# A change to a kernel

A Trainium2 kernel in raw Bass. Each change is traced through the code before it is run; then its result is given, and at the end why.

## The inputs

From the reference program:

~~~python
kernel_name = 'mk_decoder_postln_d1_seqx_r8_7aa371'
~~~

The reference program's inputs, by name, type and shape:

~~~text
x: float32 [2, 256, 256]
ctx_512: float32 [2, 512, 64]
L0_attn_Wq_down: float32 [64, 256]
L0_attn_bq_down: float32 [64]
L0_attn_Wkv_down: float32 [64, 256]
L0_attn_bkv_down: float32 [64]
L0_attn_Wq_up: float32 [128, 64]
L0_attn_bq_up: float32 [128]
L0_attn_Wk_up: float32 [128, 64]
L0_attn_bk_up: float32 [128]
L0_attn_Wv_up: float32 [256, 64]
L0_attn_bv_up: float32 [256]
L0_attn_Wo: float32 [256, 256]
L0_attn_bo: float32 [256]
L0_xattn_Wq: float32 [2048, 256]
L0_xattn_w_kc_q: float32 [16, 128, 192]
L0_xattn_w_kc_kv: float32 [16, 128, 64]
L0_xattn_W_qr: float32 [16, 192, 64]
L0_xattn_W_kr: float32 [16, 64, 64]
L0_xattn_Wo: float32 [256, 2048]
L0_ffn_gate: float32 [8, 256]
L0_ffn_expert_bias: float32 [8]
L0_ffn_w1: float32 [8, 128, 256]
L0_ffn_w2: float32 [8, 256, 128]
L0_ffn_w3: float32 [8, 128, 256]
L0_ffn_shared_w1: float32 [128, 256]
L0_ffn_shared_w2: float32 [256, 128]
L0_ffn_shared_w3: float32 [128, 256]
~~~

## The kernel

This version passes the check below. Parts that the changes do not touch are left out, as marked.

~~~python
from contextlib import ExitStack
import concourse.bass as bass
from concourse import mybir
F32 = mybir.dt.float32
F32R = mybir.dt.float32r
BF16 = mybir.dt.bfloat16
ACT = mybir.ActivationFunctionType
ALU = mybir.AluOpType
AX = mybir.AxisListType
P = 128
D = 256
T = 512
NT = T // P
SEQ = 256
NH = 16
HD = 16
NQUAD = NH // 4
NPAIR = NH // 2
LK = 512
DC = 64
NKC = LK // P
NE = 8
EPS = 1e-5
KROWS = 3 * HD
NUNIT = 2 * NPAIR
NGRP = 2 * NQUAD
ALAG = 3
LAG = 2
NQ = 2 * LAG + 1
def decoder_layer(nc, x, ctx, Wq_down, bq_down, Wkv_down, bkv_down, Wq_up, bq_up, Wk_up, bk_up, Wv_up,
# ... lines 31 to 33 left out
    with stack:
        def sb(name, shape, dt=F32, scope=stack):
            return scope.enter_context(nc.sbuf_tensor(name, shape, dt))
        def sem(name):
            return stack.enter_context(nc.semaphore(name))
# ... lines 39 to 50 left out
        probs = sb("probs", [P, 2, NKC, 512])
# ... lines 52 to 61 left out
        M_sb = sb("M_sb", [P, 2, NPAIR, P])
        U_sb = sb("U_sb", [P, NPAIR, D])
        kv_dup = sb("kv_dup", [P, 2 * NKC, 2, DC])
        KA = sb("KA", [P, 2 * LK], F32R)
        KB = sb("KB", [DC + 4, 2 * LK], F32R)
# ... lines 67 to 92 left out
        wqr1 = sb("wqr1", [P, NPAIR, DC], scope=early)
# ... lines 94 to 98 left out
        wkrT = sb("wkrT", [P, NPAIR, P], scope=early)
        WoP_nat = sb("WoP_nat", [P, 2, NH, 32], scope=early)
        kv_scope = ExitStack()
        kv_raw = sb("kv_raw", [P, 2 * NKC, DC], scope=kv_scope)
        kvc_sb = sb("kvc_sb", [P, NKC, DC], scope=kv_scope)
        kvs_sb = sb("kvs_sb", [P, NKC, DC], scope=kv_scope)
        kv_tmp = sb("kv_tmp", [P, 2 * NKC, DC], scope=kv_scope)
        kv_scope.close()
        QS = sb("QS", [P, NPAIR, T], F32R, scope=early)
        KS = sb("KS", [P, NPAIR, T], F32R, scope=early)
        wkr = sb("wkr", [P, NPAIR, P], scope=early)
# ... lines 110 to 115 left out
        ctxn = sb("ctxn", [P, NPAIR, T], scope=late)
# ... lines 117 to 125 left out
        QA = sb("QA", [P, NQ, 2, SEQ], F32R, scope=late)
        QB = sb("QB", [DC + 4, NQ, 2, SEQ], F32R, scope=late)
# ... lines 128 to 143 left out
        before = sb("before", [P, NE, NE], scope=late)
# ... lines 145 to 187 left out
        hi_sb = sem("hi_sb")
        lo_sb = sem("lo_sb")
        scratch_w = [sem(f"scratch_w{h}") for h in range(2)]
        stack_ld = [sem(f"stack_ld{h}") for h in range(2)]
        max_ps = sem("max_ps")
        max_sb = sem("max_sb")
        mhi_sb = sem("mhi_sb")
        msplit_sb = sem("msplit_sb")
        mT_ps = sem("mT_ps")
        mT_sb = sem("mT_sb")
        m_ld = [sem(f"m_ld{i}") for i in range(NGRP)]
        exp_ps = sem("exp_ps")
        exp_sb = sem("exp_sb")
        pv_done = sem("pv_done")
        ct_sb = sem("ct_sb")
        sum_ps = sem("sum_ps")
        sums_sb = sem("sums_sb")
        rcp_sb = sem("rcp_sb")
        cn_sb = sem("cn_sb")
        C_ps = sem("C_ps")
        C_out = sem("C_out")
        D_ps = sem("D_ps")
        D_out = sem("D_out")
        M_ps = sem("M_ps")
        M_out = sem("M_out")
        WoT_ps = sem("WoT_ps")
        WoT_out = sem("WoT_out")
        U_ps = sem("U_ps")
        U_out = sem("U_out")
        kv_rot = sem("kv_rot")
        kvT_ps = sem("kvT_ps")
        kvT_sb = sem("kvT_sb")
        kvT_lo = sem("kvT_lo")
        xbo = sem("xbo")
        proj_ps = [sem(f"proj_ps{k}") for k in range(2)]
        r_sb = [sem(f"r_sb{k}") for k in range(3)]
        st_sb = [sem(f"st_sb{k}") for k in range(3)]
        mv_sb = [sem(f"mv_sb{k}") for k in range(3)]
        ve_sb = [sem(f"ve_sb{k}") for k in range(3)]
        rstd_sb = [sem(f"rstd_sb{k}") for k in range(3)]
        norm_sb = [sem(f"norm_sb{k}") for k in range(3)]
        nT_ps = [sem(f"nT_ps{k}") for k in range(2)]
        nT_sb = [sem(f"nT_sb{k}") for k in range(2)]
# ... lines 231 to 236 stand in the diff
        xmsplit_sb = sem("xmsplit_sb")
        xmT_ps = sem("xmT_ps")
        xm_sb = sem("xm_sb")
        xexp_ps = sem("xexp_ps")
        xexp_sb = sem("xexp_sb")
        xadd_sb = sem("xadd_sb")
        xlast_sb = sem("xlast_sb")
        xsum_done = sem("xsum_done")
        xpv_done = sem("xpv_done")
        xrcp_sb = sem("xrcp_sb")
        ctxn_sb = sem("ctxn_sb")
        ld_moe = sem("ld_moe")
        ld_sh = sem("ld_sh")
        ew_ps = sem("ew_ps")
        ew_sb = sem("ew_sb")
        shw_ps = sem("shw_ps")
        shw_sb = sem("shw_sb")
        const2 = sem("const2")
        gate_ps = sem("gate_ps")
        gexp_sb = sem("gexp_sb")
        route = [sem(f"route{b}") for b in range(2)]
        xs_sb = sem("xs_sb")
        xeT_ps = sem("xeT_ps")
        xe_sb = sem("xe_sb")
        up_done = sem("up_done")
        sil_sb = sem("sil_sb")
        hid_sb = sem("hid_sb")
        down_done = sem("down_done")
        stored = sem("stored")
        scratch = nc.dram_tensor("head_scratch", [2, 2, NPAIR, 2 * HD, T], F32, kind="Internal").ap()
        block = stack.enter_context(nc.Block())
        x_rows = x.rearrange("b (u p) d -> p (b u) d", p=P)
        wo_view = xWo.rearrange("(c p) n -> p c n", p=P)
        @block.sync
        def _(sp):
            sp.dma_start(x_nat[:], x_rows).then_inc(ld_x, 16)
            sp.dma_start(wd_nat[0:DC, :], Wkv_down).then_inc(ld_down, 16)
            sp.dma_start(wd_nat[DC:P, :], Wq_down).then_inc(ld_down, 16)
            sp.dma_start(wu_nat[:, 0:DC], Wk_up).then_inc(ld_up, 16)
            sp.dma_start(wu_nat[:, DC:P], Wq_up).then_inc(ld_up, 16)
            sp.dma_start(wv_nat[:], Wv_up.rearrange("(c p) l -> p c l", p=P)).then_inc(ld_up, 16)
            bd = bkv_down.rearrange("(p a) -> p a", a=1)
            sp.dma_start(bias_d[0:DC, :], bd).then_inc(ld_bias, 16)
# ... lines 280 to 341 left out
            for i in range(NGRP):
# ... lines 343 to 347 left out
                for hh in range(4):
                    h = 4 * g + hh
                    r0 = 64 * (h % 2) + KROWS
                    sp.dma_start(QS[r0:r0 + 2, h // 2, b * SEQ:(b + 1) * SEQ].bitcast(F32),
                                 mT[2 * hh:2 * hh + 2, i % 2, :].bitcast(F32)).then_inc(m_ld[i], 16)
            sp.wait_ge(M_out, NPAIR)
            sp.wait_ge(U_out, NPAIR)
            sp.wait_ge(exp_sb, 4 * NGRP)
# ... lines 356 to 366 left out
        def _(pool):
# ... lines 368 to 376 left out
            g.memset(ones64[:], 1.0).then_inc(consts, 1)
            g.memset(eps_col[:], EPS).then_inc(consts, 1)
            g.memset(mhalf[:], -0.5).then_inc(consts, 1)
            g.memset(own_rows[:], 1.0).then_inc(mask_set, 1)
            pool.wait_ge(mask_set, 1)
            g.affine_select(out=own_rows[:], in_=own_rows[:], pattern=[[-2, 2]], compare_op=ALU.is_ge, fill=0.0,
                            base=0, channel_multiplier=1).then_inc(mask_set, 1)
            pool.wait_ge(mask_set, 2)
            g.affine_select(out=own_rows[:], in_=own_rows[:], pattern=[[2, 2]], compare_op=ALU.is_ge, fill=0.0,
                            base=1, channel_multiplier=-1).then_inc(mask_set, 1)
            g.tensor_copy(identb[:], ident[:]).then_inc(consts, 1)
            pool.wait_ge(ld_kv, 48)
            for b in range(2):
                bs = slice(NKC * b, NKC * b + NKC)
                H = DC // 2
                g.tensor_tensor(kv_tmp[:, bs, 0:H], kv_raw[:, bs, H:DC], kvs_sb[:, :, 0:H], ALU.mult).then_inc(kv_rot, 1)
                g.tensor_tensor(kv_tmp[:, bs, H:DC], kv_raw[:, bs, 0:H], kvs_sb[:, :, H:DC], ALU.mult).then_inc(kv_rot, 1)
                g.tensor_tensor(kv_dup[:, bs, 0, :], kv_raw[:, bs, :], kvc_sb[:], ALU.mult).then_inc(kv_rot, 1)
                pool.wait_ge(kv_rot, 5 * b + 3)
                g.tensor_tensor(kv_dup[:, bs, 0, :], kv_dup[:, bs, 0, :], kv_tmp[:, bs, :], ALU.add).then_inc(kv_rot, 1)
                pool.wait_ge(kv_rot, 5 * b + 4)
                g.tensor_copy(kv_dup[:, bs, 1, :], kv_dup[:, bs, 0, :]).then_inc(kv_rot, 1)
            g.memset(V1[:], 0.0).then_inc(v_init, 1)
            g.memset(WoP_nat[:], 0.0).then_inc(v_init, 1)
            pool.wait_ge(v_init, 2)
            g.memset(V1[:, :, :, HD:HD + 1], 1.0).then_inc(v_init, 1)
            pool.wait_ge(ld_wos, 16)
            for c in range(2):
                g.tensor_copy(WoP_nat[:, c, :, 0:HD],
                              wos_nat[:, c, :].rearrange("p (h r) -> p h r", r=HD)).then_inc(wop_pad, 1)
            g.memset(sel[:], 0.0).then_inc(consts, 1)
            pool.wait_ge(consts, 7)
            g.affine_select(out=sel[:].rearrange("p (g r) -> p g r", g=4), in_=sel[:].rearrange("p (g r) -> p g r", g=4),
                            pattern=[[-32, 4], [0, 32]], compare_op=ALU.not_equal, fill=1.0,
                            base=-HD, channel_multiplier=1).then_inc(consts, 1)
            pool.wait_ge(ld_bo, 16)
            pool.wait_ge(xT_ps, 2)
            for t in range(NT):
                g.tensor_tensor(x_nat[:, t, :], x_nat[:, t, :], bo_row[:], ALU.add).then_inc(xbo, 1)
            def reciprocal_root(k, t):
                pool.wait_ge(mv_sb[k], t + 1)
                g.tensor_tensor(rstd[:, k, t, 0:1], mv[:, k, t, 1:2], eps_col[:], ALU.add).then_inc(ve_sb[k], 1)
                pool.wait_ge(ve_sb[k], t + 1)
                g.tensor_tensor(rstd[:, k, t, 1:2], rstd[:, k, t, 0:1], mhalf[:], ALU.pow).then_inc(rstd_sb[k], 1)
# ... lines 421 to 429 stand in the diff
                pool.dma_start(w2n[:, c, :, :], w2[:, c * P:(c + 1) * P, :].rearrange("e p h -> p e h")).then_inc(ld_moe, 16)
            g.memset(before[:], 1.0).then_inc(const2, 1)
            pool.wait_ge(const2, 1)
            g.affine_select(out=before[:], in_=before[:], pattern=[[1, NE], [-1, NE]], compare_op=ALU.is_gt, fill=0.0,
                            base=0, channel_multiplier=0).then_inc(const2, 1)
            for n in range(NUNIT + LAG - 1):
                m = n - LAG
                if m >= 0:
                    s = m % 2
                    pool.wait_ge(xexp_sb, NKC * m + 2)
                    if m >= 2:
                        pool.wait_ge(xsum_done, m - 1)
                    g.tensor_tensor(psums[:, s, :], probs[:, s, 0, :], probs[:, s, 1, :], ALU.add).then_inc(xadd_sb, 1)
                    for kc in range(2, NKC):
# ... lines 444 to 454 stand in the diff
            for t in range(NT):
                reciprocal_root(2, t)
        STEPS = 5
        PRE = 5
        def up_bank(q):
            return 4 + q % 3
        def scaled_bank(q):
            return (6, 7)[q % 2] if q < NE else (7, 1)[q % 2]
        def v_bank(t):
            return (4, 0)[t // 2]
        def query_bank(n):
            return 5 if n == 1 else 6
        @block.tensor
        def _(pe):
            def bank(k):
                return ps[:, k, :]
            pe.wait_ge(consts, 2)
            pe.wait_ge(ld_x, 16)
            for c in range(2):
                for t in range(NT):
                    mm = pe.transpose(ps[:, c, t * P:(t + 1) * P], x_nat[:, t, c * P:(c + 1) * P], ident[:])
                mm.then_inc(xT_ps, 1)
            pe.wait_ge(ld_down, 32)
            for c in range(2):
                mm = pe.transpose(ps[:, 2, c * P:(c + 1) * P], wd_nat[:, c * P:(c + 1) * P], ident[:])
            mm.then_inc(wd_ps, 1)
            pe.wait_ge(ld_up, 48)
            pe.transpose(ps[:, 3, 0:P], wu_nat[:], ident[:])
            for c in range(2):
                mm = pe.transpose(ps[0:DC, 3, P + c * P:2 * P + c * P], wv_nat[:, c, :], ident[:])
            mm.then_inc(wu_ps, 1)
            pe.wait_ge(wd_sb, 1)
            pe.wait_ge(xT_act, 1)
            pe.wait_ge(xT_dve, 1)
            for c in range(2):
                mm = pe.matmul(bank(6), WdT[:, c, :], xT[:, c, :], start=(c == 0), stop=(c == 1))
            mm.then_inc(lat_ps, 1)
            pe.wait_ge(wu_sb, 2)
            pe.wait_ge(lat_sb, 1)
            for kq in range(2):
                rows = slice(DC * kq, DC * kq + DC)
                pe.matmul(bank(2 * kq), WuT[rows, :], lat[rows, :], start=True, stop=True).then_inc(up_ps, 1)
                for s in range(2):
# ... lines 498 to 524 left out
            def attn_maxT(i):
                pe.wait_ge(msplit_sb, i + 1)
                pe.wait_ge(WoT_out, sum(1 for k in range(min(PRE + 4 * i + 6, STEPS * NPAIR)) if k % STEPS == 1))
# ... lines 528 to 531 left out
            def attn_exp(i, j):
# ... lines 533 to 540 left out
                if n >= 2:
                    pe.wait_ge(exp_sb, n - 1)
                for kc in range(2):
                    mm = pe.matmul(ps[:, 2 + n % 2, kc * SEQ:(kc + 1) * SEQ],
                                   KS[r0:r0 + KROWS + 2, h // 2, b * SEQ + kc * P:b * SEQ + (kc + 1) * P],
                                   QS[r0:r0 + KROWS + 2, h // 2, b * SEQ:(b + 1) * SEQ], start=True, stop=True)
                mm.then_inc(exp_ps, 1)
            def attn_pv(i):
                b, g = i // NQUAD, i % NQUAD
                pe.wait_ge(exp_sb, 4 * i + 4)
                if i >= 1:
                    pe.wait_ge(sums_sb, i)
                for kc in range(2):
                    for hh in range(4):
                        mm = pe.matmul(ps[32 * hh:32 * hh + 32, 4, 0:SEQ], V1[:, 2 * b + kc, 4 * g + hh, :],
                                       probs[:, i % 2, hh, kc * SEQ:(kc + 1) * SEQ], start=(kc == 0), stop=(kc == 1),
                                       tile_position=(0, 32 * hh))
# ... lines 558 to 575 left out
            def context_T():
# ... lines 577 to 579 left out
                for j in range(2 * NKC):
                    mm = pe.transpose(ps[:, 1 + j // NKC, (j % NKC) * P:(j % NKC + 1) * P],
                                      kv_dup[:, j, :, :].rearrange("p s d -> p (s d)"), ident[:])
                mm.then_inc(kvT_ps, 1)
            def wkr_T():
# ... lines 585 to 588 left out
                for p in range(NPAIR):
# ... lines 590 to 612 left out
            def step_WoT(p):
# ... lines 614 to 617 left out
                if STEPS * p + 1 - PRE >= 6:
                    pe.wait_ge(mT_sb, min(NGRP, (STEPS * p - 1 - PRE) // 4))
# ... lines 620 to 655 left out
            for k in range(PRE):
                step(k)
            for i in range(NGRP + ALAG - 1):
                for j in range(4):
                    if i < NGRP:
                        attn_max(i, j)
                    if i == 2 and j == 0:
                        padded_wo_T()
                    if i >= ALAG:
                        attn_exp(i - ALAG, j)
                    if i >= ALAG + 2 and j == 0:
                        attn_sum(i - ALAG - 2)
                    if i >= ALAG + 1 and j == 2:
                        attn_pv(i - ALAG - 1)
                    if i == NGRP and j >= 2:
                        if j == 2:
                            pe.wait_ge(max_sb, 4 * NGRP)
                        attn_proj(j - 2, ps[:, j - 2, 0:D], range(NQUAD))
                    if i == NGRP + 1 and j >= 2:
                        normed_T(0, x1, j - 2, j - 2)
                    k = PRE + 4 * i + j
                    if k < STEPS * NPAIR:
                        step(k)
                    if 1 <= i <= NGRP and j == 1:
                        attn_maxT(i - 1)
            def query(n):
                b, p = n // NPAIR, n % NPAIR
                if n == 0:
                    pe.wait_ge(nT_sb[0], 2)
                    pe.wait_ge(D_out, NPAIR)
                    pe.wait_ge(M_out, NPAIR)
                if n == NPAIR:
                    pe.wait_ge(nT_sb[0], 4)
                if n >= 2:
                    pe.wait_ge(qlo_sb, 2 * n)
                if n >= 3:
                    pe.wait_ge(xm_sb, 2 * (n - 2))
                for c in range(2):
                    mm = pe.matmul(ps[:, query_bank(n), 0:SEQ], M_sb[:, c, p, :], x1T[:, c, b * SEQ:(b + 1) * SEQ], start=(c == 0), stop=(c == 1))
                mm.then_inc(q_ps, 1)
            def xmax(n, r):
                b = n // NPAIR
                hh, qt = r // 2, r % 2
# ... lines 699 to 704 stand in the diff
                    pe.wait_ge(xmax_sb, u - 1)
# ... lines 706 to 712 stand in the diff
                pe.wait_ge(qlo_sb, 2 * min(NUNIT, n + 3))
                if n >= 1:
                    pe.wait_ge(xm_sb, 2 * n)
                for qt in range(2):
                    mm = pe.transpose(ps[0:4, 6, qt * P:(qt + 1) * P],
                                      xmsplit[:, n % 4, qt, :, :].rearrange("p h s -> p (h s)"), ident[:])
                mm.then_inc(xmT_ps, 1)
            def xexp(n, kc):
                b = n // NPAIR
                u = NKC * n + kc
                s = n % NQ
                if kc == 0:
                    pe.wait_ge(xm_sb, 2 * n + 2)
                if u == 0:
                    pe.wait_ge(exp_sb, 4 * NGRP)
                if u >= 2:
                    pe.wait_ge(xexp_sb, u - 1)
                k0 = b * LK + kc * P
                o = bank(2 + u % 2)
                pe.matmul(o, KA[:, k0:k0 + P], QA[:, s, :, :], start=True, stop=False)
                pe.matmul(o, KB[:, k0:k0 + P], QB[:, s, :, :], start=False, stop=True).then_inc(xexp_ps, 1)
            def xsum(n):
                if n == NUNIT - 1:
                    pe.wait_ge(xlast_sb, NKC - 1)
                else:
                    pe.wait_ge(xadd_sb, 3 * n + 3)
                for hh in range(2):
                    mm = pe.matmul(ps[DC * hh:DC * hh + DC, 4 + n % 2, SEQ:2 * SEQ], ones64[:],
                                   psums[:, n % 2, hh * SEQ:(hh + 1) * SEQ], start=True, stop=True)
                mm.then_inc(xsum_done, 1)
            def xpv(n, kc):
                b = n // NPAIR
                pe.wait_ge(xexp_sb, NKC * n + kc + 1)
                if kc == 0 and n < 2:
                    pe.wait_ge(sums_sb, NGRP)
                if kc == 0 and n >= 2:
                    pe.wait_ge(ctxn_sb, n - 1)
                for hh in range(2):
                    mm = pe.matmul(ps[DC * hh:DC * hh + DC, 4 + n % 2, 0:SEQ], kv_dup[:, NKC * b + kc, 0, :],
                                   probs[:, n % 2, kc, hh * SEQ:(hh + 1) * SEQ], start=(kc == 0), stop=(kc == NKC - 1))
                if kc == NKC - 1:
                    mm.then_inc(xpv_done, 1)
            def expert_weights(e):
# ... lines 756 to 782 left out
            def out_proj(t, p):
                o = ps[:, 7, 0:SEQ] if t < 2 else ps[:, t - 2, 0:SEQ]
                pe.wait_ge(ctxn_sb, NPAIR * (t // 2) + p + 1)
# ... lines 786 to 789 left out
                if t >= 2 and p == 0:
                    pe.wait_ge(xmax_sb, 4 * NUNIT)
                mm = pe.matmul(o, ctxn[:, p, t * P:(t + 1) * P], U_sb[:, p, :], start=(p == 0), stop=(p == NPAIR - 1))
                if p == NPAIR - 1:
# ... lines 794 to 802 left out
            def scaled_T(b, e):
                q = NE * b + e
                if q == 0:
                    pe.wait_ge(xm_sb, 2 * NUNIT)
# ... lines 807 to 813 left out
                o = ps[:, scaled_bank(q), 0:SEQ].bitcast(BF16)
                for c in range(2):
                    for u in range(2):
                        mm = pe.transpose(o[:, c * SEQ + u * P:c * SEQ + (u + 1) * P], xs[:, e, u, c * P:(c + 1) * P], identb[:])
                mm.then_inc(xeT_ps, 1)
            def up(q):
                b, e = q // (NE + 1), q % (NE + 1) - 1
                if q < 2:
                    pe.wait_ge(ctxn_sb, NUNIT - 1 + q)
                if q == 2:
                    pe.wait_ge(xe_sb, NE - 1)
                if q >= 3:
                    pe.wait_ge(hid_sb, q - 2)
                if e >= 0:
                    pe.wait_ge(xe_sb, NE * b + e + 1)
                for w in range(2):
                    for c in range(2):
                        if e < 0:
                            lhsT, rhs = sw13T[:, w, c, :], x2T[:, c, b * SEQ:(b + 1) * SEQ]
                        else:
                            lhsT, rhs = w13T[:, e, w, c, :], xe[:, b, e, c, :]
                        mm = pe.matmul(ps[:, up_bank(q), w * SEQ:(w + 1) * SEQ], lhsT, rhs, start=(c == 0), stop=(c == 1))
                mm.then_inc(up_done, 1)
            def down(q):
                b, e = q // (NE + 1), q % (NE + 1) - 1
                pe.wait_ge(hid_sb, q + 1)
                if q == 0:
                    pe.wait_ge(xexp_sb, NKC * NUNIT)
                for u in range(2):
                    o = ps[:, 2 + b, u * D:(u + 1) * D]
                    if e < 0:
                        mm = pe.matmul(o, hsh[:, b, u * P:(u + 1) * P], sw2T[:], start=(u == 0), stop=False,
                                       skip_group_check=True)
                    else:
                        mm = pe.matmul(o, hid[:, q % 3, u * P:(u + 1) * P], w2T[:, e, :], start=False,
                                       stop=(e == NE - 1), skip_group_check=True)
                mm.then_inc(down_done, 1)
            query(0)
            query(1)
            for n in range(NUNIT + LAG + 1):
                for r in range(4):
                    if n == 0:
                        attn_exp(NGRP - 1, r)
                    if n < 3 and r == 0:
# ... lines 858 to 865 stand in the diff
                        attn_pv(NGRP - 2 + n)
                    if n in (3, 4) and r < 2:
                        if n == 3 and r == 0:
                            pe.wait_ge(mT_sb, NGRP)
                            pe.wait_ge(WoT_out, NPAIR)
                        if n == 4 and r == 0:
                            pe.wait_ge(r_sb[0], 3)
                        attn_proj(n - 1, ps[:, 7, 0:D], (2 * r, 2 * r + 1))
                    if n == 5 and r in (1, 3):
                        if r == 1:
                            pe.wait_ge(r_sb[0], NT)
                        else:
                            pe.wait_ge(nT_sb[0], 3)
                        normed_T(0, x1, 2 + r // 2, 7)
                    if n in (6, 7, 8, 9) and r % 2 == 0:
# ... lines 881 to 898 stand in the diff
                        out_proj(3, r)
                    if n == NUNIT + 1 and r >= 2:
                        out_proj(2, 2 + r)
                        out_proj(3, 2 + r)
                    if n >= NUNIT + 1:
                        scaled_T(0, 4 * (n - NUNIT - 1) + r)
                    if r == 1 and 1 <= n <= NUNIT:
                        xmaxT(n - 1)
# ... lines 907 to 912 stand in the diff
            up(0)
            out_proj(2, 7)
            out_proj(3, 7)
            up(1)
            up(2)
            down(0)
            up(3)
            normed_T(1, x2, 2, 0)
            normed_T(1, x2, 3, 1)
            down(1)
            up(4)
            down(2)
            gate_scores(1, bank(0))
            for q in range(5, NE + 2):
                up(q)
                down(q - 2)
            down(NE)
            for e in range(2):
                scaled_T(1, e)
            down(NE + 1)
            for e in range(NE):
                up(NE + 2 + e)
                if e + 2 < NE:
                    scaled_T(1, e + 2)
                if e >= 2:
                    down(NE + e)
            down(2 * NE)
            down(2 * NE + 1)
        @block.scalar
        def _(act):
            a = nc.scalar
            act.wait_ge(xT_ps, 1)
            a.activation(xT[:, 0, :], ps[:, 0, :], ACT.Copy).then_inc(xT_act, 1)
            act.wait_ge(wu_ps, 1)
            a.activation(WuT[:], ps[:, 3, 0:P], ACT.Copy).then_inc(wu_sb, 1)
            a.activation(WvT[:], ps[0:DC, 3, P:3 * P], ACT.Copy).then_inc(wu_sb, 1)
            act.wait_ge(lat_ps, 1)
            act.wait_ge(ld_bias, 8 * 16)
            a.activation(lat[:], ps[:, 6, :], ACT.Identity, bias=bias_d[:, 0:1]).then_inc(lat_sb, 1)
            for kq in range(2):
                act.wait_ge(up_ps, 2 * kq + 1)
                a.activation(dense[:, kq, 0, :], ps[:, 2 * kq, :], ACT.Identity,
                             bias=bias_u[:, 2 * kq:2 * kq + 1]).then_inc(half_sb, 1)
                act.wait_ge(half_sb, kq + 1)
# ... lines 957 to 960 left out
            def attn_exp(i, j):
# ... lines 962 to 965 left out
                a.activation(probs[:, i % 2, j, :], ps[:, 2 + n % 2, :], ACT.Exp, scale=0.25).then_inc(exp_sb, 1)
# ... lines 967 to 1002 left out
            def step(k):
# ... lines 1004 to 1008 left out
                if k == 1:
# ... lines 1010 to 1013 left out
                    a.activation(KB[0:DC, :], KA[0:DC, :].bitcast(F32), ACT.Copy).then_inc(kvT_sb, 1)
            for k in range(PRE):
                step(k)
            for i in range(NGRP + ALAG - 1):
                for j in range(4):
# ... lines 1019 to 1024 left out
                    if i == NGRP + 1 and j >= 2:
                        normed_T(0, x1T, j - 2, j - 2)
                    k = PRE + 4 * i + j
                    if k < STEPS * NPAIR:
                        step(k)
                    if 1 <= i <= NGRP and j == 1:
# ... lines 1031 to 1036 left out
            def query_hi(n):
                act.wait_ge(q_ps, n + 1)
                for rows in range(2):
                    for hh in range(2):
                        h = slice(DC * hh, DC * hh + DC)
                        o = h if rows == 0 else slice(DC * (1 - hh), DC * (1 - hh) + DC)
                        a.activation(QA[o, n % NQ, hh, :], ps[h, query_bank(n), 0:SEQ], ACT.Copy).then_inc(qhi_sb, 1)
            def xexp(n, kc):
                u = NKC * n + kc
                act.wait_ge(xexp_ps, u + 1)
                if kc == 0 and n >= 2:
                    act.wait_ge(xpv_done, n - 1)
                    act.wait_ge(xadd_sb, 3 * n - 3)
                a.activation(probs[:, n % 2, kc, :], ps[:, 2 + u % 2, :], ACT.Exp).then_inc(xexp_sb, 1)
# ... lines 1051 to 1057 left out
                if r < 2:
                    a.activation(sw13T[:, r].rearrange("p b c -> p (b c)"), ps[:, 7, 0:SEQ], ACT.Copy).then_inc(shw_sb, 1)
                elif r == 2:
                    a.activation(sw2T[:], ps[:, 7, 0:SEQ], ACT.Copy).then_inc(shw_sb, 1)
                else:
                    a.activation(gateT[:].rearrange("p a b -> p (a b)"), ps[:, 7, 0:2 * NE], ACT.Copy).then_inc(shw_sb, 1)
            def gate_exp(b, o):
                act.wait_ge(gate_ps, b + 1)
                a.activation(gexp[:, 2 * b:2 * b + 2].rearrange("p a b -> p (a b)"), o[:, 0:2 * NE], ACT.Exp,
                             scale=-1.0).then_inc(gexp_sb, 1)
            def scaled_T(q):
                act.wait_ge(xeT_ps, q + 1)
                a.activation(xe[:, q // NE, q % NE].rearrange("p c q -> p (c q)"),
                             ps[:, scaled_bank(q), 0:SEQ].bitcast(BF16), ACT.Copy).then_inc(xe_sb, 1)
            def silu(q):
                act.wait_ge(up_done, q + 1)
                if q >= 3:
                    act.wait_ge(hid_sb, q - 2)
                a.activation(sil[:, q % 3, :], ps[:, up_bank(q), 0:SEQ], ACT.Silu).then_inc(sil_sb, 1)
            def maxima_rows(n):
                act.wait_ge(xmT_ps, n + 1)
                for hh in range(2):
                    a.activation(QB[DC:DC + 4, n % NQ, hh, :], ps[0:4, 6, 0:SEQ], ACT.Copy,
                                 scale=own_rows[0:4, hh:hh + 1]).then_inc(xm_sb, 1)
            act.wait_ge(mask_set, 3)
            query_hi(0)
            query_hi(1)
            for n in range(NUNIT + LAG + 1):
                for r in range(4):
                    if LAG <= n < NUNIT + LAG:
                        xexp(n - LAG, r)
                    if n == 0:
                        attn_exp(NGRP - 1, r)
                    if n < 3 and r == 0:
                        attn_sums_out(NGRP - 3 + n)
                    if n < 2 and r == 2:
                        attn_ct(NGRP - 2 + n)
                    if n == 5 and r in (1, 3):
                        normed_T(0, x1T, 2 + r // 2, 7)
                    if r == 1 and 1 <= n <= NUNIT:
                        maxima_rows(n - 1)
                    if r == 3 and n + 2 < NUNIT:
                        query_hi(n + 2)
                    if n in (6, 7, 8, 9) and r % 2 == 0:
# ... lines 1102 to 1112 stand in the diff
            for q in range(4):
                silu(q)
            normed_T(1, x2T, 2, 0)
            normed_T(1, x2T, 3, 1)
            silu(4)
            gate_exp(1, ps[:, 0, :])
            for q in range(5, NE + 2):
                silu(q)
            scaled_T(NE)
            scaled_T(NE + 1)
            for e in range(NE):
                silu(NE + 2 + e)
                if e + 2 < NE:
                    scaled_T(NE + e + 2)
        @block.vector
        def _(dve):
            v = nc.vector
            v.memset(KS[:].bitcast(F32), 1.0).then_inc(ones_ready, 1)
            v.memset(KB[:].bitcast(F32), 1.0).then_inc(ones_ready, 1)
            dve.wait_ge(xT_ps, 2)
            v.tensor_copy(xT[:, 1, :], ps[:, 1, :]).then_inc(xT_dve, 1)
            dve.wait_ge(wd_ps, 1)
            v.tensor_copy(WdT[:].rearrange("p a b -> p (a b)"), ps[:, 2, 0:D]).then_inc(wd_sb, 1)
            dve.wait_ge(ld_bias, 8 * 16)
            dve.wait_ge(ld_rope, 32)
            for kq in range(2):
                dve.wait_ge(hi_sb, kq + 1)
                v.tensor_tensor(dlo[:, kq, 0, :], dense[:, kq, 0, :], dhi[:, kq, 0, :].bitcast(F32), ALU.subtract).then_inc(lo_sb, 1)
                dve.wait_ge(up_ps, 2 * kq + 2)
                if kq == 1:
                    dve.wait_ge(rot_sb, 1)
                v.scalar_tensor_tensor(out=rtmp[:, 0, :], in0=ps[:, 2 * kq + 1, :], scalar=bias_u[:, 2 * kq + 1:2 * kq + 2],
                                       in1=rs[:], op0=ALU.add, op1=ALU.mult).then_inc(rot_tmp, 1)
                v.tensor_tensor(rtmp[:, 1, :], dense[:, kq, 0, :], rc[:], ALU.mult).then_inc(rot_tmp, 1)
                dve.wait_ge(rot_tmp, 2 * kq + 2)
                v.tensor_tensor(dense[:, kq, 1, :], rtmp[:, 0, :], rtmp[:, 1, :], ALU.add).then_inc(rot_sb, 1)
            for kq in range(2):
                dve.wait_ge(hi_sb, 2 + kq + 1)
                v.tensor_tensor(dlo[:, kq, 1, :], dense[:, kq, 1, :], dhi[:, kq, 1, :].bitcast(F32), ALU.subtract).then_inc(lo_sb, 1)
            dve.wait_ge(v_ps, 1)
            dve.wait_ge(ld_bv, 16)
            dve.wait_ge(v_init, 3)
            for tt in range(2):
                for k in range(2):
# ... lines 1157 to 1186 left out
            for i in range(NGRP + ALAG - 1):
                if i == NGRP + 1:
                    for t in range(2):
                        norm_apply(0, t, x1)
                for j in range(4):
                    if i < NGRP:
# ... lines 1193 to 1205 left out
                if i < NGRP:
# ... lines 1207 to 1214 left out
                if i == NGRP:
# ... lines 1216 to 1218 left out
            def query_lo(n):
                for hh in range(2):
                    dve.wait_ge(qhi_sb, 4 * n + 4)
                    h = slice(DC * hh, DC * hh + DC)
                    v.tensor_tensor(QB[0:DC, n % NQ, hh, :], ps[h, query_bank(n), 0:SEQ], QA[h, n % NQ, hh, :].bitcast(F32),
                                    ALU.subtract).then_inc(qlo_sb, 1)
            def xmax(n, r):
                u = 4 * n + r
                hh, qt = r // 2, r % 2
                dve.wait_ge(xmax_ps, u + 1)
                v.tensor_reduce(xmneg[:, n % 4, qt, hh:hh + 1], ps[:, u % 2, :], AX.X, ALU.max,
# ... lines 1230 to 1239 left out
            def xrecip(n):
                dve.wait_ge(xsum_done, n + 1)
                dve.wait_ge(xpv_done, n + 1)
                if n >= 2:
                    dve.wait_ge(ctxn_sb, n - 1)
                v.reciprocal(xrcp[:, n % 2, :], ps[:, 4 + n % 2, SEQ:2 * SEQ]).then_inc(xrcp_sb, 1)
            def xnorm(n):
                b, p = n // NPAIR, n % NPAIR
                dve.wait_ge(xrcp_sb, n + 1)
                v.tensor_tensor(ctxn[:, p, b * SEQ:(b + 1) * SEQ], ps[:, 4 + n % 2, 0:SEQ], xrcp[:, n % 2, :],
                                ALU.mult).then_inc(ctxn_sb, 1)
            def routing(b):
                ts = slice(2 * b, 2 * b + 2)
                dve.wait_ge(gexp_sb, b + 1)
                if b == 0:
                    dve.wait_ge(ld_sh, 80)
                    dve.wait_ge(const2, 2)
                v.tensor_scalar(gsc[:, 0, ts], gexp[:, ts], 1.0, None, ALU.add).then_inc(route[b], 1)
                dve.wait_ge(route[b], 1)
                v.reciprocal(gsc[:, 1, ts], gsc[:, 0, ts]).then_inc(route[b], 1)
                dve.wait_ge(route[b], 2)
                v.tensor_tensor(gsc[:, 2, ts], gsc[:, 1, ts], ebias[:].unsqueeze(1).broadcast_to([P, 2, NE]), ALU.add).then_inc(route[b], 1)
                dve.wait_ge(route[b], 3)
                mine = gsc[:, 2, ts, :].unsqueeze(3).broadcast_to([P, 2, NE, NE])
                other = gsc[:, 2, ts, :].unsqueeze(2).broadcast_to([P, 2, NE, NE])
                v.tensor_tensor(cmp[:, ts, :, 1, :], other, mine, ALU.is_equal).then_inc(route[b], 1)
                v.tensor_tensor(cmp[:, ts, :, 0, :], other, mine, ALU.is_gt).then_inc(route[b], 1)
                dve.wait_ge(route[b], 4)
                v.tensor_tensor(cmp[:, ts, :, 1, :], cmp[:, ts, :, 1, :], before[:].unsqueeze(1).broadcast_to([P, 2, NE, NE]),
                                ALU.mult).then_inc(route[b], 1)
                dve.wait_ge(route[b], 6)
                v.tensor_reduce(gsc[:, 0, ts], cmp[:, ts].rearrange("p t e s j -> p t e (s j)"), AX.X, ALU.add).then_inc(route[b], 1)
                dve.wait_ge(route[b], 7)
                v.scalar_tensor_tensor(out=gsc[:, 3, ts], in0=gsc[:, 0, ts], scalar=1.5, in1=gsc[:, 1, ts], op0=ALU.is_lt,
                                       op1=ALU.mult).then_inc(route[b], 1)
            def scaled(b, e):
                if e == 0:
                    dve.wait_ge(route[b], 8)
                q = NE * b + e
                if b == 1:
                    dve.wait_ge(xeT_ps, e + 1)
                for u in range(2):
                    ins = v.tensor_scalar(xs[:, e, u, :], x2[:, 2 * b + u, :], gsc[:, 3, 2 * b + u, e:e + 1], None, ALU.mult)
                ins.then_inc(xs_sb, 1)
# ... lines 1284 to 1307 stand in the diff
                    attn_norm(NGRP - 3 + n)
                if n < NUNIT:
                    xmax(n, 3)
                    xmax_split(n)
                if n in (3, 4):
# ... lines 1313 to 1318 stand in the diff
                if n == NUNIT + 1:
                    for kc in range(1, NKC):
                        dve.wait_ge(xexp_sb, NKC * (NUNIT - 1) + kc + 1)
                        if kc == 1:
                            dve.wait_ge(xsum_done, NUNIT - 2)
                        else:
                            dve.wait_ge(xlast_sb, kc - 1)
                        s = (NUNIT - 1) % 2
                        v.tensor_tensor(psums[:, s, :], probs[:, s, 0, :] if kc == 1 else psums[:, s, :], probs[:, s, kc, :],
                                        ALU.add).then_inc(xlast_sb, 1)
            def hidden(q):
                dve.wait_ge(sil_sb, q + 1)
                b, e = q // (NE + 1), q % (NE + 1) - 1
                dst = hsh[:, b, :] if e < 0 else hid[:, q % 3, :]
                if q >= 3:
                    dve.wait_ge(down_done, q - 2)
                v.tensor_tensor(dst, sil[:, q % 3, :], ps[:, up_bank(q), SEQ:2 * SEQ], ALU.mult).then_inc(hid_sb, 1)
            hidden(0)
            for t in (2, 3):
                norm_stats(1, t, ps[:, t - 2, 0:D], x1)
            for t in (2, 3):
                norm_apply(1, t, x2)
            for q in range(1, 5):
                hidden(q)
            routing(1)
            for q in range(5, NE + 1):
                hidden(q)
            for e in range(4):
                scaled(1, e)
            hidden(NE + 1)
            for t in range(2):
                norm_stats(2, t, ps[:, 2, t * D:(t + 1) * D], x2)
            for e in range(NE):
                hidden(NE + 2 + e)
                if e + 4 < NE:
                    scaled(1, e + 4)
                if e == 1:
                    norm_apply(2, 0, y)
                    norm_apply(2, 1, y)
            for t in (2, 3):
                norm_stats(2, t, ps[:, 3, (t - 2) * D:(t - 1) * D], x2)
            for t in (2, 3):
                norm_apply(2, t, y)
_INS = ['x', 'ctx_512', 'L0_attn_Wq_down', 'L0_attn_bq_down', 'L0_attn_Wkv_down', 'L0_attn_bkv_down', 'L0_attn_Wq_up',
# ... lines 1363 to 1366 left out
def rotary_tables():
# ... lines 1368 to 1374 left out
    angle = (np.arange(LK, dtype=np.float32)[:, None] * inv[None, :]).astype(np.float32)
# ... lines 1376 to 1378 left out
    rows = lambda a: np.ascontiguousarray(a.reshape(NKC, P, DC).transpose(1, 0, 2))
# ... lines 1380 to 1394 left out
~~~

## The check

Each version is built for the chip and then run in the instruction-level simulator with its race detector on. The run must end, and the outputs must be finite and agree with the reference within bounds. A version can fail by a data race, a semaphore race, a deadlock, NaN or inf, wrong values, a read of memory that it has not written, or a refusal by the build. The simulator fills memory that was never written with NaN and refuses most reads of bytes that still belong to an earlier tile.

## Change 1, to the kernel above

~~~diff
--- before.py
+++ after.py
@@ -231,6 +231,7 @@
         q_ps = sem("q_ps")
         qhi_sb = sem("qhi_sb")
         qlo_sb = sem("qlo_sb")
+        qzero = sem("qzero")
         xmax_ps = sem("xmax_ps")
         xmax_sb = sem("xmax_sb")
         xmhi_sb = sem("xmhi_sb")
@@ -421,9 +422,15 @@
             pool.wait_ge(consts, 8)
             for t in range(2):
                 reciprocal_root(0, t)
-            pool.wait_ge(exp_sb, 4 * NGRP)
             pool.wait_ge(M_out, NPAIR)
             pool.wait_ge(U_out, NPAIR)
+            def blank_maxima(n):
+                pool.wait_ge(q_ps, n + 1)
+                g.memset(QB[DC:DC + 4, n % NQ, :, :].bitcast(F32), 0.0).then_inc(qzero, 1)
+                pool.wait_ge(qzero, n + 1)
+            blank_maxima(0)
+            blank_maxima(1)
+            pool.wait_ge(exp_sb, 4 * NGRP)
             pool.dma_start(w1n[:], w1.rearrange("e h i -> h e i")).then_inc(ld_moe, 16)
             pool.dma_start(w3n[:], w3.rearrange("e h i -> h e i")).then_inc(ld_moe, 16)
             for c in range(2):
@@ -444,11 +451,17 @@
                         pool.wait_ge(xexp_sb, NKC * m + kc + 1)
                         pool.wait_ge(xadd_sb, 3 * m + kc - 1)
                         g.tensor_tensor(psums[:, s, :], psums[:, s, :], probs[:, s, kc, :], ALU.add).then_inc(xadd_sb, 1)
+                if n + 2 < NUNIT:
+                    if m >= 0:
+                        pool.wait_ge(xadd_sb, 3 * m + 3)
+                    else:
+                        pool.wait_ge(const2, 2)
+                    blank_maxima(n + 2)
                 if n in (3, 4):
                     reciprocal_root(0, n - 1)
-                if n == NPAIR + LAG + 2:
+                if n == NPAIR + LAG + 3:
                     reciprocal_root(1, 0)
-                if n == NPAIR + LAG + 3:
+                if n == NPAIR + LAG + 4:
                     reciprocal_root(1, 1)
             reciprocal_root(1, 2)
             reciprocal_root(1, 3)
@@ -699,6 +712,7 @@
                 u = 4 * n + r
                 s = n % NQ
                 if r == 0:
+                    pe.wait_ge(qzero, n + 1)
                     pe.wait_ge(qhi_sb, 4 * n + 4)
                     pe.wait_ge(qlo_sb, 2 * n + 2)
                 if u >= 2:
@@ -706,7 +720,7 @@
                 q = slice(qt * P, qt * P + P)
                 o = bank(u % 2)
                 pe.matmul(o, QA[:, s, hh, q], KA[:, b * LK:(b + 1) * LK], start=True, stop=False)
-                pe.matmul(o, QB[0:DC, s, hh, q], KB[0:DC, b * LK:(b + 1) * LK],
+                pe.matmul(o, QB[:, s, hh, q], KB[:, b * LK:(b + 1) * LK],
                           start=False, stop=True).then_inc(xmax_ps, 1)
             def xmaxT(n):
                 pe.wait_ge(xmsplit_sb, n + 1)
@@ -858,8 +872,6 @@
                         attn_sum(NGRP - 3 + n)
                     if n < NUNIT:
                         xmax(n, r)
-                    if n >= LAG + 1:
-                        xpv(n - LAG - 1, r)
                     if LAG <= n < NUNIT + LAG:
                         xexp(n - LAG, r)
                     if n < 2 and r == 2:
@@ -881,18 +893,18 @@
                         expert_weights(2 * (n - 6) + r // 2)
                     if n == NE + 2:
                         shared_weights(r)
-                    if n == NE + 3:
+                    if n == NE + 4:
                         out_proj(0, 2 * r)
                         out_proj(0, 2 * r + 1)
-                    if n == NE + 4 and r >= 1:
+                    if n == NE + 5 and r >= 1:
                         for p in range(3 * (r - 1), min(3 * r, NPAIR)):
                             out_proj(1, p)
-                    if n == NE + 5 and r == 3:
+                    if n == NE + 6 and r == 3:
                         normed_T(1, x2, 0, 7)
-                    if n == NE + 6 and r == 1:
+                    if n == NE + 7 and r == 1:
                         pe.wait_ge(nT_sb[1], 1)
                         normed_T(1, x2, 1, 7)
-                    if n == NE + 6 and r == 3:
+                    if n == NE + 7 and r == 3:
                         gate_scores(0, ps[:, 7, 0:SEQ])
                     if n == NUNIT:
                         out_proj(2, r)
@@ -907,6 +919,8 @@
                     if r == 3 and n + 2 < NUNIT:
                         query(n + 2)
                 if n >= LAG + 1:
+                    for kc in range(NKC):
+                        xpv(n - LAG - 1, kc)
                     xsum(n - LAG - 1)
             out_proj(2, 6)
             out_proj(3, 6)
@@ -1102,11 +1116,11 @@
                         expert_weights(2 * (n - 6) + r // 2)
                     if n == NE + 2:
                         shared_weights(r)
-                    if n == NE + 5 and r == 3:
+                    if n == NE + 6 and r == 3:
                         normed_T(1, x2T, 0, 7)
-                    if n == NE + 6 and r == 1:
+                    if n == NE + 7 and r == 1:
                         normed_T(1, x2T, 1, 7)
-                    if n == NE + 6 and r == 3:
+                    if n == NE + 7 and r == 3:
                         gate_exp(0, ps[:, 7, 0:SEQ])
                     if n >= NUNIT + 1:
                         scaled_T(4 * (n - NUNIT - 1) + r)
@@ -1284,24 +1298,21 @@
             query_lo(0)
             query_lo(1)
             for n in range(NUNIT + LAG + 2):
-                if n == NPAIR + LAG + 2:
+                if n == NPAIR + LAG + 3:
                     norm_stats(1, 0, ps[:, 7, 0:SEQ], x1)
-                if n == NPAIR + LAG + 5:
+                if n == NPAIR + LAG + 6:
                     routing(0)
                 if n < NUNIT:
                     xmax(n, 0)
-                if n == NPAIR + LAG + 3:
+                if n == NPAIR + LAG + 4:
                     norm_apply(1, 0, x2)
                     norm_stats(1, 1, ps[:, 7, 0:SEQ], x1)
-                if n == NPAIR + LAG + 4:
+                if n == NPAIR + LAG + 5:
                     norm_apply(1, 1, x2)
                 if n in (4, 5):
                     norm_apply(0, n - 2, x1)
                 if n < NUNIT:
                     xmax(n, 1)
-                if n >= LAG + 2:
-                    xrecip(n - LAG - 2)
-                    xnorm(n - LAG - 2)
                 if n < NUNIT:
                     xmax(n, 2)
                 if n < 3:
@@ -1313,6 +1324,9 @@
                     norm_stats(0, n - 1, ps[:, 7, 0:D], x_nat)
                 if n + 2 < NUNIT:
                     query_lo(n + 2)
+                if n >= LAG + 2:
+                    xrecip(n - LAG - 2)
+                    xnorm(n - LAG - 2)
                 if n == NUNIT:
                     for e in range(NE):
                         scaled(0, e)
~~~

### Trace

1. The diff, hunk by hunk.
- A semaphore `qzero`.
- Pool: the wait `exp_sb >= 4*NGRP` moves below two `blank_maxima` calls. Each waits `q_ps`, memsets `QB[64:68, n%5, :, :]`, and waits `qzero`.
- Pool loop: `blank_maxima(n+2)` for n+2 < 16, after the adds of unit m. `reciprocal_root(1,0/1)` comes one trip later (13, 14).
- PE `xmax`: waits `qzero >= n+1`, and the second matmul takes all 68 rows of QB and KB.
- PE `xpv`: moves from one kc per r to four together before `xsum`.
- PE `out_proj`, `normed_T`, `gate_scores` come one trip later. ACT `normed_T` and `gate_exp` do as well.
- DVE: `norm_stats`/`norm_apply`/`routing` one trip later. `xrecip`/`xnorm` move from after `xmax(n,1)` to after `query_lo(n+2)`.

2. Constants: NUNIT=16, NPAIR=8, LAG=2, NQ=5, NGRP=8. PE loop n=0..18, DVE loop n=0..19, Pool loop n=0..16.

3. Is the new memset legal? It covers partitions 64..67, starts at 64, is F32 in SBUF on Pool, and 0.0 is written through a bitcast. QB has 68 partitions. The matmul contracts K=68 from partition 0 on both sides, and `xexp` already uses all of `KB` and `QB` this way. The operands are legal.

4. Do KB rows 64..67 have a writer? `v.memset(KB[:].bitcast(F32), 1.0)` sets all 68 rows to 1, and ACT then overwrites only `KB[0:DC, :]`. With QB rows 64..67 at zero, the product adds 0 × 1. `xmax` values are therefore unchanged, provided the rows hold zero when PE reads them.

5. Who else writes those rows? `maxima_rows(n)` writes `QB[DC:DC+4, n%NQ]` after `xmT_ps >= n+1`. That follows `xmaxT(n)` at PE trip n+1, which waits `xmsplit_sb >= n+1`. The split follows all four of DVE's `xmax(n)` reduces, each gated by `xmax_ps`. So the maxima write comes after every xmax(n) read, and it also follows the memset, which xmax(n) awaited through `qzero`.

6. Does the memset for slot n%5 follow the old readers? Slot n was last used by unit n-5, read by `xexp(n-5, 0..3)`. In the Pool loop trip k, `blank_maxima(k+2)` first waits `xadd_sb >= 3m+3`, m=k-2, which follows `xexp_sb >= 4m+4` = all exps of unit k-2. The unit that shares the slot is k+2-5 = k-3, exp'd earlier in ACT order and PE order. For k=3: slot 0, unit 0; Pool's wait covers unit 1. Closed by `pool.wait_ge(xadd_sb, 3 * m + 3)`. For k=0,1 the slots are 2 and 3, never used before. For k=2, m=0: slot 4, unused. Closed.

7. Is QB aliased with early-scope memory? QB has `scope=late`, and the early tensors `QS`, `KS`, `wkr`, `wqr1`, `WoP_nat` may overlap it. The first two memsets were placed before the wait `exp_sb >= 4*NGRP`. Previously no Pool late write ran before `exp_sb` = 32. The remaining waits are `M_out >= 8`, `U_out >= 8` and `q_ps >= n+1`.
QS and KS are read by `attn_exp(NGRP-1, r)`, which PE issues in the n=0 trip, after `query(0)` and `query(1)`. If QB slots 0 and 1 overlap QS or KS, the memset would race those reads. Other early writers already give evidence: `query_lo(0)` on DVE writes QB[0:64, 0] and `query_hi(0)` on ACT writes QA, both after `q_ps` and with `attn_exp(7, r)` still ahead. DVE's `query_lo(0)` has no printed wait on `exp_sb`.

8. Does that show QB slots 0 and 1 clear of QS? A passing version writes QB partitions 0..63 in slots 0 and 1 in that window, but the memset touches 64..67. The tensors reserve the same bytes on every partition, so the column range is the same; the live parts on rows 64..67 may differ. QS and KS use rows up to 64+48+2=114, so their columns are live on both halves: `r0 = 64*(h%2)+KROWS`, and unit 7 (heads 12..15) reads both halves of pairs 6 and 7. A column shared with live QS or KS would have collided for h even in rows 0..49 also. So QB's first two slots lie off the live parts of QS and KS. The layout order (lines 110 to 115 and 117 to 125) is left out.

9. Other early tensors under those columns, `wqr1` and `wo`, are read by PE instructions whose outputs feed `M_out` and `U_out`, and Pool waits for both to reach 8. `q_ps >= 1` itself follows `query(0)`, which PE reaches after its steps, with `D_out` awaited. mT or staging DMA sources cannot be placed from the printed lines. sp's QS loads are awaited in left-out lines. The early position is not shown to fail.

10. Deadlock on start: PE `xmax(0,0)` waits `qzero >= 1`; Pool needs `q_ps >= 1` and M/U. Before them Pool runs `reciprocal_root(0, t)` for t=0,1, fed by `mv_sb[0]` from DVE during the earlier loop. That does not depend on `xmax(0)`. PE `query(0)` itself waits `nT_sb[0] >= 2`, which needs those roots. `U_out` is complete from pre-loop steps. At PE trip 0, `attn_exp(7,0)` precedes `xmax(0,0)`, and no Pool wait on it precedes `qzero`=2. Closed; this is why the wait moved below.

11. Steady state. Pool trip 0 must get past `exp_sb >= 32`, then DMA issues, `const2`, then `blank_maxima(2)` on `q_ps >= 3`. `query(2)` is at PE trip 0, r=3; it waits `qlo_sb >= 4`. `exp_sb` 32 arrives in PE/ACT trip 0. `xmax(2,0)` needs `qzero >= 3`: available. Trip 1: `blank_maxima(3)`; `query(3)` needs `xm_sb >= 2`, from `maxima_rows(0)` at trip 1. Good.
Trip k≥2: `blank_maxima(k+2)` needs `xadd` of unit k-2, so `xexp(k-2,3)`, in PE trip k; needed by PE at trip k+2. Inside the adds, m≥2 waits `xsum_done >= m-1`, xsum(m-2), issued by PE at trip m+1=k-1. At k=4, m=2: xsum(0) at PE trip 3. Good. Pool trips 3 and 4 call `reciprocal_root(0, 2/3)` after the blank, so `mv_sb[0]` from DVE trips 3 and 4 is not ahead of the needed blanks: Pool trip 3's root must finish before `blank_maxima(6)`, wanted by PE trip 6. DVE trip 3 stats follow `attn_proj(2)` at PE trip 3. Closed.

12. Moved `xpv`: four kc at the end of trip n for unit n-3. ACT `xexp(n,0)` waits `xpv_done >= n-1`, unit n-2, issued at PE trip n+1; ACT runs it at trip n+2. PE trip n+2 `xexp(n)` is later than trip n+1's end. Good. `xpv(u,0)` for u≥2 waits `ctxn_sb >= u-1`, i.e. xnorm(u-2), DVE trip u-2+4 = u+2, while PE is at trip u+3.
DVE trip u+2 now runs xnorm after `xmax(u+2,3)`, split and `query_lo(u+4)`. `query_lo` needs `qhi` from `query(u+4)` at PE trip u+2, r=3, before PE trip u+3. No cycle. xrecip(u-2) needs xsum(u-2), PE trip u+1 end. Good.

13. Banks 4 and 5: `query(1)` uses bank 5, and xpv(1,0) first writes bank 5 at trip 4, long after `qlo`. Concurrent reads: DVE reads unit v's bank while PE writes unit v+1 in the other bank. PE xpv(v+2) waits `ctxn_sb`. `xsum(v+2)` follows it in PE order. `xpv(0)`, bank 4, waits `sums_sb >= 8`; attn_pv(7) readers: `attn_ct` on ACT at trip 1, and `sums_sb` orders the rest as before. `xsum(n)` overlap with the own-group start flag: xpv's group is now closed before xsum opens, which clears bits only after the pv sum is complete. Closed.

14. The out_proj shift: ctxn for b=0 complete means xnorm(7), DVE trip 11, at its end. `out_proj(0, 6/7)` in PE trip 12 (NE+4), r=3, waits `ctxn_sb >= 8`. `out_proj(1)` at trip 13 and its bank 7 handoff waits a reader: DVE `norm_stats(1,0)` at trip 13 start (NPAIR+LAG+3), before `xmax(13,0)`. Left-out waits (786 to 789) likely tie the two. PE trip 13 r=1 reaches out_proj(1), needing stats(0), which DVE does first in trip 13. Fine.
`norm_stats(1,1)` at DVE trip 14 between `xmax(14,0)` and `xmax(14,1)`: it needs out_proj(1) from PE trip 13. `norm_apply(1,0)` at trip 14 needs rstd from Pool's `reciprocal_root(1,0)` at Pool trip 13, after `blank_maxima(15)` there (13+2=15<16), needing `xadd` of unit 11. Its exps come at PE trip 13. Adds need xsum(9), PE trip 12. Good. Pool trip 14 root(1,1) needs `mv` from DVE trip 14; m=12 exps at PE trip 14. `norm_apply(1,1)` is DVE trip 15. Good.

15. Tail of PE: `normed_T(1,x2,0,7)` at trip 14 r=3, needs norm_apply(1,0) at DVE 14. `normed_T(1,x2,1,7)` at trip 15 r=1 needs norm_apply(1,1), DVE trip 15 after xmax(15,0); PE r=0 supplies that. `gate_scores(0)` at trip 15 r=3, then `out_proj(2, r)` on bank 7? For t≥2 it uses `ps[:, t-2]`, banks 0 and 1, from trip 16 with `xmax_sb >= 64`. No clash. ACT gate_exp at trip 15 r=3, `routing(0)` DVE trip 16 start, before `scaled(0,e)` at trip 16. `scaled_T` at PE trip 17 on banks 6, 7 after gate exp; its waits are partly left out, but xs follows `routing`, which follows `gexp_sb`. `xs_sb` closes it.

16. Out_proj(2/3, p) at PE trip 16, r=0..3: p=r needs `ctxn_sb >= 8+p+1` = 12 at r=3, xnorm(11), DVE trip 15 end. Good. At trip 17, r=2,3 give p=4,5 (2+r): `ctxn_sb >= 14`, xnorm(13), DVE trip 17. That needs xsum(13), issued at PE trip 16's end. DVE trip 17 before xnorm(13): the printed block `if n == NUNIT + 1` waits on exps and sits after it. DVE trip 16: xnorm(12) then scaled(0, e). Lines between 898 and 907 put `out_proj(2, r)` before the pv block of the same trip, but its waits need only the xsum of earlier trips, so nothing waits on its own future.
PE trip 18 end: xpv(15), xsum(15) needs `xlast_sb >= 3`, from DVE trip 17, which waits `xsum_done >= 14`, xsum(13). Good. `scaled_T(0, 0)` at trip 17 waits `xm_sb >= 32`. Trip 18's xpv(15,0) waits `ctxn_sb >= 14`. `out_proj(2,6)` after loop: `ctxn_sb >= 15`, xnorm(14), DVE trip 18, needing xsum(14) at PE trip 17's end. Good. `up(0)` waits ctxn 15, `up(1)` 16: DVE trip 19.

17. Semaphore overlap: DVE `xrecip` and `xadd` counters are single-producer. `qzero` has one producer, Pool, and Pool waits each. `q_ps`, `xadd_sb` are also single. Does `blank_maxima` write concurrently with DVE `query_lo` on rows 0..63 and ACT on QA? For `query_lo` the partitions are disjoint, and QA is another tensor.

18. Weighing: every traced wait has an earlier producer, and the values are unchanged by zero rows. The riskiest new access is the early `blank_maxima(0)`/`(1)` memset over late-scope columns. It is closed only by `pool.wait_ge(M_out, NPAIR)`, `pool.wait_ge(U_out, NPAIR)`, `q_ps` and the same-column writes of `query_lo`. The residual risk is a race there against an early tensor. The forecast is a pass.

Verdict before the run: it passes the check (chance of passing: 77 in 100).

### Result

The version passed the check. It also gave the right result on a Trainium2 chip.

## Why change 1 passed

A near version failed with a data race:

~~~text
RaceCondition: Serialization hazard (Pool instruction with Q7 core 0 writing SBUF partitions 64-79 then Pool instruction with Q7 core 4 writing SBUF partitions 64-79): the earlier instruction is Pool instruction #45 and engine Pool is only synchronized with Pool instructions through #44 when the current instruction issues; two Q7 cores both reading, or both writing, the same 16 SBUF partitions at the same time can corrupt data and hang the Pool engine (seen on trn2 hardware). Make the Pool engine wait for the earlier instruction's completion before it issues the current one.
Earlier instruction:
[cut]
~~~

From that version to this one:

~~~diff
--- before.py
+++ after.py
@@ -428,4 +428,5 @@
                 pool.wait_ge(q_ps, n + 1)
                 g.memset(QB[DC:DC + 4, n % NQ, :, :].bitcast(F32), 0.0).then_inc(qzero, 1)
+                pool.wait_ge(qzero, n + 1)
             blank_maxima(0)
             blank_maxima(1)
@@ -452,4 +453,8 @@
                         g.tensor_tensor(psums[:, s, :], psums[:, s, :], probs[:, s, kc, :], ALU.add).then_inc(xadd_sb, 1)
                 if n + 2 < NUNIT:
+                    if m >= 0:
+                        pool.wait_ge(xadd_sb, 3 * m + 3)
+                    else:
+                        pool.wait_ge(const2, 2)
                     blank_maxima(n + 2)
                 if n in (3, 4):
~~~

The riskiest new access is the Pool memset of `QB[DC:DC + 4, n % NQ, :, :]`. It starts at partition 64, so Q7 core 0 serves those rows, while a Pool instruction over all 128 partitions serves 64-79 with core 4. The Trainium skill's GPSIMD page says consecutive Pool instructions are no barrier between cores; the message adds that two cores writing the same 16 partitions need a completion wait.

`pool.wait_ge(qzero, n + 1)` closes memset-then-wide. `pool.wait_ge(xadd_sb, 3 * m + 3)`, or `pool.wait_ge(const2, 2)`, closes wide-then-memset before the loop's calls. `blank_maxima(0)` follows the roots through `q_ps`, since `query(0)` waits `nT_sb[0]`.

The near version had the `q_ps` wait but lacked the `qzero`, `xadd_sb` and `const2` waits that the diff adds, and failed core 0 first, then core 4. The message's pair is cut. Likely #45 is `blank_maxima(1)` and the later one `g.memset(before[:], 1.0)`: `exp_sb >= 4 * NGRP` already implies the first memset, because PE waits `qzero` at `xmax(0, 0)` before the last `attn_exp`, but not the second. The reverse order without its waits was not run alone. Values hold because rows 64-67 are zero when `xmax` reads them, and `maxima_rows` fills them later.

The trace in hindsight. The forecast was right. Step 6 decided slot reuse, and steps 4 and 5 decided that zero rows leave `xmax` unchanged. The trace never considered that a memset starting at partition 64 puts core 0 on rows which core 4 serves in a full-height instruction. Step 6 used the `xadd_sb` wait only for slot reuse, which the printed `pool.wait_ge(xexp_sb, NKC * m + kc + 1)` of the adds orders already, and step 17 noted that Pool waits each `qzero` without that reason. Steps 7, 8 and 14 leaned on left-out lines, for the early tensors' layout and the waits in `out_proj`. The pass settles the aliasing doubt of step 18 for the simulator, and the chip run gave the right result.

To carry over. When a change adds a Pool compute instruction whose operand starts at a partition other than 0, check that a completion wait separates it, before and after, from Pool instructions that reach the same 16 partitions through another Q7 core.
